# A change to a kernel

A Trainium2 kernel in raw Bass. Each change is traced through the code before it is run; then its result is given, and at the end why.

## The inputs

From the reference program:

~~~python
kernel_name = 'mk_adaln_d1_jaxref_r4_b2df3d'
~~~

The reference program's inputs, by name, type and shape:

~~~text
L0_attn_x: float32 [2, 2048, 256]
L0_attn_Wq: float32 [256, 256]
L0_attn_bq: float32 [256]
L0_attn_Aq: float32 [8, 256]
L0_attn_Bq: float32 [256, 8]
L0_attn_Wk: float32 [256, 256]
L0_attn_bk: float32 [256]
L0_attn_Ak: float32 [8, 256]
L0_attn_Bk: float32 [256, 8]
L0_attn_Wv: float32 [256, 256]
L0_attn_bv: float32 [256]
L0_attn_Av: float32 [8, 256]
L0_attn_Bv: float32 [256, 8]
L0_attn_Wo: float32 [256, 256]
L0_attn_bo: float32 [256]
L0_attn_Ao: float32 [8, 256]
L0_attn_Bo: float32 [256, 8]
L0_ffn_gate_w: float32 [8, 256]
L0_ffn_shared_gate: float32 [512, 256]
L0_ffn_shared_up: float32 [512, 256]
L0_ffn_shared_down: float32 [256, 512]
L0_ffn_r_gate: float32 [8, 512, 256]
L0_ffn_r_up: float32 [8, 512, 256]
L0_ffn_r_down: float32 [8, 256, 512]
L0_c: float32 [2, 256]
L0_wmod: float32 [256, 1536]
~~~

## The kernel

This version passes the check below. Parts that the changes do not touch are left out, as marked.

~~~python
from contextlib import ExitStack
import numpy as np
import concourse.bass as bass
from concourse import mybir
F32 = mybir.dt.float32
BF16 = mybir.dt.bfloat16
U32 = mybir.dt.uint32
ALU = mybir.AluOpType
ACT = mybir.ActivationFunctionType
AX = mybir.AxisListType
P = 128
B, S, D = 2, 2048, 256
H, DH = 16, 16
R = 8
LORA_SCALE = 2.0
F, E = 512, 8
T = B * S
HALF = D // P
FC = F // P
CH = 512
NCH = T // CH
CPB = S // CH
TPC = CH // P
NT = T // P
KT = S // P
NH = B * H
NTILE = NT + E - 1
NSLOT = NTILE * P
ZERO = 3
EPS = 1e-5
AHEAD = 2
HROWS = 4 * DH
LROWS = 2 * DH
HT = KT // 2
HS = S // 2
PAIRS = HT * CPB
LEAD = 12
UNITS = 2 * PAIRS
STACK = 16 * 8
LOWS = 16 * 6
MROWS = LOWS + 16 * 4
UQ = 2 * D // P
EARLY = 2 * CPB
SLOTS = 6
BESIDE = 8
TAGS = 4
XW = D + TAGS
RING = 3
TURN_AT = 2
NSC = 4
NX = 4
NB = 3
# ... lines 53 to 58 stand in the diff
class Region:
    def __init__(self, nc, start, end):
        self.nc, self.at, self.end = nc, start, end
    def __call__(self, name, shape, dt=F32):
        size = int(np.prod(shape[1:])) * (2 if dt == BF16 else 4)
        t = self.nc.alloc_sbuf_tensor_at(name, shape, dt, offset=self.at)
        self.at += -(-size // 32) * 32
        assert self.at <= self.end, name
        return t
class Steps:
    def __init__(self, eng, sem):
        self.eng, self.sem, self.count, self.loop = eng, sem, 0, None
    def __call__(self, ins):
        ins.then_inc(self.sem, 1)
        self.count += 1
        self.eng.wait_ge(self.sem, self.count if self.loop is None else self.loop + self.count)
    def turns(self, index, per):
        self.loop, self.first = index * per, self.count
    def close(self, trips, per):
        assert self.count == self.first + per, (self.count, self.first, per)
        self.count, self.loop = self.first + trips * per, None
class Ring:
    def __init__(self):
        self.place, self.released = {}, []
        count = {"dve": 0, "act": 0}
        for n in range(NH + 1):
            for m in range(PAIRS if n < NH else 0):
                for u in range(2):
                    self.add((n, m, u), "dve", count)
                if n and m == TURN_AT:
                    self.add((n - 1, "turned"), "act", count)
        self.add((NH - 1, "turned"), "act", count)
        self.total = count
    def add(self, what, engine, count):
        self.place[what] = len(self.released)
        count[engine] += 1
        self.released.append((engine, count[engine]))
    def bank(self, what):
        return 4 + self.place[what] % RING
    def made(self, what):
        return self.place[what] + 1
    def taken(self, what):
        return self.released[self.place[what]][1]
def buffers(name, shape, dt, region, n=2):
    return [region(f"{name}{i}", shape, dt) for i in range(n)]
def block_kernel(nc, io, out):
    with ExitStack() as ctx:
        def sem(name):
            return ctx.enter_context(nc.semaphore(name))
        ps = ctx.enter_context(nc.psum_tensor("ps", [P, 8, 512], F32))
        def scratch(name, shape, dt=F32):
            return nc.dram_tensor(name, shape, dt, kind="Internal").ap()
        qk_dram = scratch("qk_parts", (2, 3, B * D, S), BF16)
        o_dram = scratch("head_out", (NH, P, CH))
        rl_dram = scratch("inverse_sums", (NH * CPB, CH))
        n2_dram = scratch("n2_rows", (NCH, P, TPC, D))
        mod_dram = scratch("ffn_modulation", (B, 2, D))
        x1_dram = scratch("x1_rows", (NCH, P, TPC, D))
        xg_dram = scratch("biased_rows", (CPB, P, TPC, D))
        x2_dram = scratch("x2_rows", (T + P, D))
        xs_dram = scratch("sorted_in", (NSLOT, XW))
        top = nc.sbuf_usable_end // 32 * 32
        queries_at = top - NB * 2 * 2 * HS
        expert_bytes = E * 4 * (2 * HALF * F + FC * D)
        experts_at = top - expert_bytes
        held = Region(nc, -(-nc.sbuf_base // 32) * 32, experts_at)
        ident = held("ident", [P, P])
        eps = held("eps", [P, 1])
        woT = held("woT", [P, HALF, D])
        gateT = held("gateT", [P, HALF, E])
        rowmod = held("rowmod", [P, B, 4, D])
        gbo = held("gbo", [P, B, D])
        colffn = held("colffn", [P, B, 2, HALF])
        wgT = held("wgT", [P, HALF, F])
        wuT = held("wuT", [P, HALF, F])
        wdT = held("wdT", [P, FC, D])
        ones = held("ones", [P, P])
        zero_row = held("zero_row", [P, XW])
        sums = held("sums", [P, CH])
        tags = held("tags", [P, NT + 1, TAGS])
        iotas = held("iotas", [P, E + NT + NTILE])
        stage_at = held.at
        r = Region(nc, stage_at, experts_at)
        v_all = r("v_all", [P, NT, D])
        order = ((NH - 2) % NB, (NH - 3) % NB, (NH - 1) % NB)
        vs = {n: r(f"vs{n}", [P, KT, 32]) for n in order[:2]}
        k_high, k_low = {}, {}
        for n in order:
            k_high[n], k_low[n] = r(f"k_high{n}", [P, S], BF16), r(f"k_low{n}", [P, S], BF16)
        vs[order[2]] = r(f"vs{order[2]}", [P, KT, 32])
        mb = buffers("mb", [KT, 2, P], BF16, r, NB)
        head_out = r("head_out_sb", [P, CH])
        prob_at = r.at
        prob = r("prob", [P, 2, S])
        mx = buffers("mx", [P, KT, CPB], F32, r)
        mneg = r("mneg", [P, KT])
        r = Region(nc, queries_at, top)
        q_high = buffers("q_high", [P, HS], BF16, r, NB)
        q_low = buffers("q_low", [P, HS], BF16, r, NB)
        r = Region(nc, experts_at, queries_at)
        cT = r("cT", [P, HALF, B])
        cS = r("cS", [P, HALF, B])
        cB = r("cB", [P, HALF, B, P])
        wmod = r("wmod", [P, HALF, 6 * D])
        wT = r("wT", [P, 4, HALF, D])
        wqkv = r("wqkv", [P, 3, HALF, D])
        bqk = r("bqk", [P, 4])
        bqk_in = r("bqk_in", [P, 4])
        bv_row = r("bv_row", [P, D])
        bo_row = r("bo_row", [P, D])
        colmod = r("colmod", [P, 2, HALF, B])
        gtmp_at = r.at
        x_t = [v_all[:, KT + TPC * g:KT + TPC * (g + 1), :] for g in range(CPB)]
        x_t += [t[:] for t in buffers("x_t", [P, TPC, D], F32, r, CPB)]
        hT = buffers("hT", [P, HALF, CH], F32, r)
        qf = buffers("qf", [P, CH], F32, r, UQ)
        parts = buffers("parts", [P, 3, CH], BF16, r, SLOTS)
# ... lines 176 to 181 stand in the diff
        gtmp = Region(nc, gtmp_at, queries_at)("gtmp", [P, 2, B, 2, D])
        r = Region(nc, prob_at, experts_at)
        rest = buffers("rest", [P, CH], F32, r, UQ)
        adapters_at = r.at
        loA = r("loA", [R, 4, D])
        loB = r("loB", [R, 4, D])
        r = Region(nc, adapters_at, experts_at)
        hT += [r(f"hT{n}", [P, HALF, CH]) for n in range(2, CPB)]
        r = Region(nc, experts_at, top)
        rgT = r("rgT", [P, E, HALF, F])
        ruT = r("ruT", [P, E, HALF, F])
        rdT = r("rdT", [P, E, FC, D])
        late_at = experts_at - 4 * (P + NT * E)
        r = Region(nc, late_at, experts_at)
        before = r("before", [P, P])
        logits = r("logits", [P, NT, E])
        down_at = top - E * 4 * FC * D
        up_at = down_at - E * 4 * HALF * F
        r = Region(nc, up_at, down_at)
        l_in = buffers("l_in", [P, HALF, CH], F32, r, CPB)
        o_in = buffers("o_in", [P, HALF, CH], F32, r, CPB)
        xg = buffers("xg", [P, TPC, D], F32, Region(nc, down_at, queries_at), CPB)
        o_first = buffers("o_first", [P, HALF, CH], F32, Region(nc, stage_at, stage_at + 4 * KT * D), CPB)
        r = Region(nc, stage_at, late_at)
        h2T = r("h2T", [P, HALF, T])
        after_h2T = r.at
        xg += [r(f"xg{g}", [P, TPC, D]) for g in range(CPB, NCH)]
        n2 = buffers("n2", [P, TPC, D], F32, r, NN2)
        after_n2 = r.at
        sgate = buffers("sgate", [P, CH], F32, r)
        hid = [r("hid0", [P, FC, CH])]
        onehot = r("onehot", [P, NT, E])
        ra = r("ra", [P, NT, E])
        rb = r("rb", [P, NT, E])
        rt = r("rt", [P, NT, E])
        rmax = r("rmax", [P, NT])
        rix = r("rix", [P, NT])
        slot = r("slot", [P, NT], U32)
        cmp8 = r("cmp8", [P, E, NT])
        segs = r("segs", [P, 4, E])
        tcmp = r("tcmp", [P, NTILE, E])
        tile_f = r("tile_f", [P, NTILE])
        tile_e = r("tile_e", [P, NTILE], U32)
        cix = buffers("cix", [P, 1], U32, r, NX)
        stats2 = buffers("stats2", [P, TPC, 6], F32, r)
        mv2 = r("mv2", [P, NCH, TPC, 2])
        std2 = r("std2", [P, NCH, TPC])
        shift2 = r("shift2", [P, NCH, TPC])
        xs = [r("xs0", [P, XW])]
        eout = buffers("eout", [P, D], F32, Region(nc, after_n2, after_n2 + 2 * 4 * CH), NX)
        r = Region(nc, after_h2T, after_n2)
        xr = buffers("xr", [P, TPC, D], F32, r)
        hid.append(r("hid1", [P, FC, CH]))
        ymod = r("ymod", [P, TPC, D])
        sc_x = buffers("sc_x", [P, XW], F32, r, NSC)
        xs += [r(f"xs{n}", [P, XW]) for n in range(1, NX)]
        r = Region(nc, stage_at, after_h2T)
        xsT = buffers("xsT", [P, HALF, P], F32, r)
        esig = buffers("esig", [P, FC, P], F32, r)
        ehT = buffers("ehT", [P, FC, P], F32, r)
        x2_in = buffers("x2_in", [P, D], F32, r, NX)
        gsel = buffers("gsel", [P, D], F32, r)
        gate_w = buffers("gate_w", [P, HALF, F], F32, r)
        up_w = buffers("up_w", [P, HALF, F], F32, r)
        block = ctx.enter_context(nc.Block())
        s_chain = {e: sem(f"chain_{e}") for e in ("dve", "pool")}
        s_hold = sem("s_hold")
        s_eps = sem("s_eps")
        s_adapters = sem("s_adapters")
        s_const = sem("s_const")
        s_bv = sem("s_bv")
        s_wT = sem("s_wT")
        s_wT_late = sem("s_wT_late")
        s_wmod = sem("s_wmod")
# ... lines 256 to 261 stand in the diff
        s_weff = sem("s_weff")
        s_mrow = sem("s_mrow")
        s_mcol = sem("s_mcol")
        s_colmod = sem("s_colmod")
        s_mod = sem("s_mod")
        s_gates = sem("s_gates")
        s_x = [sem(f"s_xload{g}") for g in range(NCH)]
        s_var = sem("s_var")
        s_std = sem("s_std")
        s_norm = sem("s_norm")
        s_xn_free = sem("s_xn_free")
        s_hT = sem("s_hT")
        s_unit = sem("s_unit")
        s_qbank_free = sem("s_qbank_free")
        s_rest = sem("s_rest")
        s_mid = sem("s_mid")
        s_qf_free = sem("s_qf_free")
        s_parts = [sem(f"s_parts{o}") for o in range(SLOTS)]
        s_v = sem("s_v")
        s_vbank_free = sem("s_vbank_free")
        s_stack = [sem(f"s_stack{p}") for p in range(NB)]
        s_stack_first = sem("s_stack_first")
        s_rows = sem("s_rows")
        s_ones = sem("s_ones")
        s_vs = sem("s_vs")
        s_max = sem("s_max")
        s_ring = sem("s_ring")
        s_turned = sem("s_turned")
        s_mb = sem("s_mb")
        s_neg = sem("s_neg")
        s_mrows = [sem(f"s_mrows{p}") for p in range(NB)]
        s_score = sem("s_score")
        s_exp_free = sem("s_exp_free")
        s_prob_free = sem("s_prob_free")
        s_head = sem("s_head")
        s_hstore = sem("s_hstore")
        s_expert = sem("s_expert")
        s_expert_late = sem("s_expert_late")
        s_zero = sem("s_zero")
        s_sums = sem("s_sums")
        s_rl = sem("s_rl")
        s_rlst = sem("s_rlst")
        s_wo = sem("s_wo")
        s_modst = sem("s_modst")
        s_colffn = sem("s_colffn")
        s_xin = sem("s_xin")
        s_xb = sem("s_xb")
        s_xgst = sem("s_xgst")
        s_xg = sem("s_xg")
        s_oin = sem("s_oin")
        s_on = sem("s_on")
        s_olast = [sem(f"s_olast{c}") for c in range(CPB)]
        s_onlast = sem("s_onlast")
        s_op = sem("s_op")
        s_x1 = sem("s_x1")
        s_x1st = sem("s_x1st")
        s_var2 = sem("s_var2")
        s_std2 = sem("s_std2")
        s_shift2 = sem("s_shift2")
        s_n2 = sem("s_n2")
        s_n2st = [sem(f"s_n2st{u}") for u in range(NN2)]
        s_n2T = sem("s_n2T")
        s_h2T = sem("s_h2T")
        s_lgp = sem("s_lgp")
        s_lg = sem("s_lg")
        s_before = sem("s_before")
        s_oh = sem("s_oh")
        s_rank = sem("s_rank")
        s_route = sem("s_route")
        s_sig = sem("s_sig")
        s_scaled = sem("s_scaled")
        s_shifted = sem("s_shifted")
        s_scx = [sem(f"s_scx{u}") for u in range(NSC)]
        s_scat = [sem(f"s_scat{u}") for u in range(NSC)]
        s_xr = [sem(f"s_xr{u}") for u in range(2)]
        s_gu = sem("s_gu")
        s_silu = sem("s_silu")
        s_gu_free = sem("s_gu_free")
        s_y = sem("s_y")
        s_x2 = sem("s_x2")
        s_x2st = [sem(f"s_x2st{u}") for u in range(2)]
        s_xs = [sem(f"s_xs{u}") for u in range(NX)]
        s_xsc = sem("s_xsc")
        s_xs_free = sem("s_xs_free")
        s_xsT = sem("s_xsT")
        s_egate = sem("s_egate")
        s_eup = sem("s_eup")
        s_esig = sem("s_esig")
        s_ehT = sem("s_ehT")
        s_gate_w = sem("s_gate_w")
        s_up_w = sem("s_up_w")
        s_ey = sem("s_ey")
        s_eout = sem("s_eout")
        s_sel = sem("s_sel")
        s_ix = sem("s_ix")
        s_x2in = [sem(f"s_x2in{u}") for u in range(NX)]
        s_out = sem("s_out")
        s_ost = [sem(f"s_ost{u}") for u in range(NX)]
# ... lines 360 to 366 stand in the diff
        rows = lambda dram, t, n: dram[bass.ds(t * P, n * P), :].rearrange("(t p) d -> p t d", p=P)
        def root(act, g, n=1):
            act.wait_ge(s_var, g + n)
            act.activation(std[:, g:g + n, :], mv[:, g:g + n, :, 1], ACT.Sqrt, bias=eps[:, 0:1]).then_inc(s_std, n)
        def moments(dve, step, g):
            dve.wait_ge(s_x[g], 16)
            for t in range(TPC):
                st = dve.bn_stats(stats[g % 2][:, t, :], x_t[g][:, t, :])
            step(st)
            hold(dve)
            for t in range(TPC):
                a = dve.bn_aggr(mv[:, g, t, :], stats[g % 2][:, t, :])
            a.then_inc(s_var, 1)
        def normalize(dve, step, g):
            dve.wait_ge(s_std, g + 1)
            step(dve.reciprocal(std[:, g, :], std[:, g, :]))
            for t in range(TPC):
                a = dve.tensor_scalar(x_t[g][:, t, :], x_t[g][:, t, :], mv[:, g, t, 0:1], std[:, g, t:t + 1],
                                      ALU.subtract, ALU.mult)
            a.then_inc(s_norm, 1)
        def load_rows(eng, g):
            eng.dma_start(x_t[g], rows(io["x"], g * TPC, TPC)).then_inc(s_x[g], 16)
        def parts_stored(eng, units):
# ... lines 390 to 395 stand in the diff
                sp.dma_start(dst[:], src).then_inc(s_const, 16)
            sp.dma_start(wT[:, 0:2], io["wT"][:, 0:2]).then_inc(s_wT, 16)
            load_rows(sp, 1)
            load_rows(sp, 2)
            sp.dma_start(wT[:, 2:4], io["wT"][:, 2:4]).then_inc(s_wT_late, 16)
            load_rows(sp, 3)
            dst, src = first_loads[-1]
            sp.dma_start(dst[:], src).then_inc(s_bv, 16)
            for g in range(CPB, NCH):
                load_rows(sp, g)
            sp.dma_start(wmod[:, :, 512:], io["wmod"][:, :, 512:]).then_inc(s_wrow, 16)
        def setup_scalar(act):
# ... lines 408 to 416 stand in the diff
        def adapt(pe, first):
            for m in range(first, first + 2):
                for k in range(HALF):
                    mm = pe.matmul(ps[:, 4 + m, k * D:(k + 1) * D], loA[:, m, k * P:(k + 1) * P], loB[:, m, :],
                                   start=True, stop=True)
            mm.then_inc(s_lora, 1)
        def turn_chunk(pe, g):
            pe.wait_ge(s_norm, g + 1)
            wait(pe, s_hT, g)
            for k in range(HALF):
                for t in range(TPC):
# ... lines 428 to 436 stand in the diff
                for k in range(HALF):
# ... lines 438 to 445 stand in the diff
                for m in range(first, first + 2):
                    dst = wqkv[:, m] if m < 3 else woT[:]
                    w = dve.scalar_tensor_tensor(dst.rearrange("p k d -> p (k d)"), ps[:, 4 + m, :], LORA_SCALE,
                                                 wT[:, m].rearrange("p k d -> p (k d)"), ALU.mult, ALU.add)
                w.then_inc(s_weff, 1)
            step(dve.memset(eps[:], EPS))
            dve.memset(ones[:], 1.0)
            step(dve.memset(zero_row[:, 0:D], 0.0))
# ... lines 454 to 470 stand in the diff
            effective(2)
            dve.wait_ge(s_csilu, 1)
            dve.tensor_copy(cB[:], cS[:].unsqueeze(3).to_broadcast([P, HALF, B, P])).then_inc(s_crow, 1)
        def scale_modulation(pool, step):
            pool.wait_ge(s_mod, 4)
            step(pool.tensor_scalar(rowmod[:, :, 2, :], rowmod[:, :, 2, :], 1.0, None, ALU.add))
        def gate(pool, step, v):
            g, mag, sign = rowmod[:, :, v, :], gtmp[:, 0, :, v // 3, :], gtmp[:, 1, :, v // 3, :]
            step(pool.tensor_scalar(sign, g, 0.0, 2.0, ALU.is_ge, ALU.mult))
            step(pool.tensor_scalar(sign, sign, -1.0, None, ALU.add))
            step(pool.tensor_tensor(mag, sign, g, ALU.mult))
            step(pool.tensor_scalar(mag, mag, 0.25, None, ALU.max))
            step(pool.tensor_tensor(g, sign, mag, ALU.mult))
        def gate_bias(pool):
            pool.tensor_tensor(gbo[:], rowmod[:, :, 0, :], bo_row[:].unsqueeze(1).to_broadcast([P, B, D]),
                               ALU.mult).then_inc(s_gates, 1)
            pool.wait_ge(s_gates, 1)
        def project_sync(sp):
            def store(g, *which):
                for o in which:
                    n, half = unit(g, o), o % 2
                    sp.wait_ge(s_qf_free, UQ + n + 1)
                    dst = qk_dram[o // 2].rearrange("s (b c) t -> c s b t", b=B)
                    b, j = g // CPB, g % CPB
                    sp.dma_start(dst[half * P:(half + 1) * P, :, b:b + 1, j * CH:(j + 1) * CH].squeeze(2),
                                 parts[n % SLOTS][:]).then_inc(s_parts[n % SLOTS], 16)
            for g in range(CPB):
                store(g, 0, 2)
            parts_stored(sp, EARLY)
            stack_high(sp, (0, 0), 0)
            store(0, 1)
            store(0, 3)
            stack_low(sp, (0, 0), 0)
            store(1, 1)
            stack_low(sp, (0, 0), 1)
            store(1, 3)
            stack_high(sp, (0, 1), 0)
            store(2, 1)
            stack_high(sp, (0, 1), 1)
            store(2, 3)
            stack_low(sp, (0, 1), 0)
            store(3, 1)
            stack_low(sp, (0, 1), 1)
            store(3, 3)
            for dst, src in late_loads:
                sp.dma_start(dst[:], src).then_inc(s_late, 16)
            for g in range(CPB, NCH - 1):
                store(g, *range(UQ))
            store(NCH - 1, 0, 1)
            maxima(sp, (0, 0))
            store(NCH - 1, 2, 3)
        def project_tensor(pe):
            pe.sem_inc(s_v, 1)
            def qk(g, o, pair=None):
                n = unit(g, o)
                pe.wait_ge(s_qbank_free, n + 1)
                for k in range(HALF):
                    if k and pair is not None:
                        max_pair(pe, (0, 0), pair)
                    mm = pe.matmul(ps[:, 2 + n % 2, :], wqkv[:, o // 2, k, (o % 2) * P:(o % 2 + 1) * P],
                                   hT[g % CPB][:, k, :], start=(k == 0), stop=(k == 1))
                mm.then_inc(s_unit, 1)
            def modulation(c):
                wait(pe, s_mod, c - 1)
                for k in range(HALF):
                    mm = pe.matmul(ps[:, c % 2, :], cB[:, k, c // 2, :],
                                   wmod[:, k, (c % 2 + 1) * 512:(c % 2 + 2) * 512], start=(k == 0), stop=(k == 1))
                mm.then_inc(s_mrow, 1)
            def v(g, half):
                pe.wait_ge(s_vbank_free, 2 * g + half + 1)
                for c in range(2):
                    t = 2 * half + c
                    for k in range(HALF):
                        mm = pe.matmul(ps[:, 7, c * D:(c + 1) * D], hT[g % CPB][:, k, t * P:(t + 1) * P],
                                       wqkv[:, 2, k, :], start=(k == 0), stop=(k == 1))
# ... lines 546 to 556 stand in the diff
                    turn_chunk(pe, CPB)
                for i in range(2):
                    qk(g, 1 + 2 * i)
                    v(g, i)
            for g in range(CPB, NCH - 1):
                turn_chunk(pe, g + 1)
                pe.wait_ge(s_hT, g + 1)
                for i in range(2):
                    m = 10 * (g - CPB) + 5 * i
                    qk(g, 2 * i, m)
                    max_pair(pe, (0, 0), m + 1)
                    qk(g, 2 * i + 1, m + 2)
                    max_pair(pe, (0, 0), m + 3)
                    v(g, i)
                    max_pair(pe, (0, 0), m + 4)
            g = NCH - 1
            pe.wait_ge(s_hT, NCH)
            pe.wait_ge(s_crow, 1)
            pe.wait_ge(s_wrow, 16)
            qk(g, 0)
            max_pair(pe, (0, 0), PAIRS - 2)
            modulation(0)
            max_pair(pe, (0, 0), PAIRS - 1)
            qk(g, 1)
            max_pair(pe, (0, 1), 0)
            v(g, 0)
            max_pair(pe, (0, 1), 1)
            modulation(1)
            max_pair(pe, (0, 1), 2)
            turn_maxima(pe, (0, 0))
            qk(g, 2)
            max_pair(pe, (0, 1), 3)
            modulation(2)
            max_pair(pe, (0, 1), 4)
            qk(g, 3)
            max_pair(pe, (0, 1), 5)
            v(g, 1)
            max_pair(pe, (0, 1), 6)
            modulation(3)
            max_pair(pe, (0, 1), 7)
        def project_scalar(act):
            act.sem_inc(s_qbank_free, AHEAD)
            for o in range(SLOTS):
                act.sem_inc(s_parts[o], 16)
            act.wait_ge(s_colmod, 1)
            def modulate(g):
                act.wait_ge(s_xn_free, g + 1)
                wait(act, s_v, 1 + 2 * (g - CPB + 1))
                b = g // CPB
                for k in range(HALF):
                    a = act.activation(hT[g % CPB][:, k, :], ps[:, k, :], ACT.Identity,
                                       bias=colmod[:, 0, k, b:b + 1], scale=colmod[:, 1, k, b:b + 1])
                a.then_inc(s_hT, 1)
            def take(g, o):
                n = unit(g, o)
                slot, bank, scale = n % UQ, 2 + n % 2, 0.25 if o < 2 else 1.0
                act.wait_ge(s_unit, n + 1)
                act.wait_ge(s_qf_free, n + 1)
                act.activation(qf[slot][:], ps[:, bank, :], ACT.Identity, bias=bqk[:, o:o + 1], scale=scale)
                act.wait_ge(s_parts[n % SLOTS], 16 * (n // SLOTS + 1))
                act.activation(parts[n % SLOTS][:, 0, :], ps[:, bank, :], ACT.Identity, bias=bqk[:, o:o + 1],
                               scale=scale).then_inc(s_qbank_free, 1)
            def take_modulation(c):
                act.wait_ge(s_mrow, c + 1)
                act.copy(rowmod[:].rearrange("p b v d -> p (b v d)")[:, c * 512:(c + 1) * 512],
                         ps[:, c % 2, :]).then_inc(s_mod, 1)
            def middle(n):
                act.wait_ge(s_rest, n + 1)
# ... lines 625 to 639 stand in the diff
            root(act, CPB, NCH - CPB)
            for g in range(CPB):
                if g == CPB - 1:
                    modulate(CPB)
                take(g, 1)
                if g:
                    middle(unit(g - 1, 3))
                take(g, 3)
                middle(unit(g, 1))
                if g == 0:
                    parts_stored(act, EARLY)
                    stack_high(act, (0, 0), 1, s_stack_first)
            for g in range(CPB, NCH - 1):
                modulate(g + 1)
                for o in range(UQ):
                    take(g, o)
                    middle(unit(g, o) - 1)
            for o in range(UQ):
                take(NCH - 1, o)
                middle(unit(NCH - 1, o) - 1)
                take_modulation(o)
                if o == 1:
                    take_turned(act, 0)
            middle(UQ * NCH - 1)
        V_AFTER = {10 * (g - CPB) + 5 * i + 3: (g, i) for g in range(CPB, NCH - 1) for i in range(2)}
        def project_vector(dve, step):
            dve.sem_inc(s_vbank_free, 1)
            def v(g, half):
                dve.wait_ge(s_v, 2 * g + half + 2)
                dve.tensor_tensor(v_all[:, TPC * g + 2 * half:TPC * g + 2 * half + 2, :],
                                  ps[:, 7, :].rearrange("p (c d) -> p c d", d=D),
                                  bv_row[:].unsqueeze(1).to_broadcast([P, 2, D]), ALU.add).then_inc(s_vbank_free, 1)
            for g in range(CPB, NCH):
                moments(dve, step, g)
            dve.wait_ge(s_bv, 16)
            for g in range(2):
                v(g, 0)
                normalize(dve, step, CPB + 2 * g)
                v(g, 1)
                normalize(dve, step, CPB + 2 * g + 1)
            for g in range(2, CPB):
                v(g, 0)
                v(g, 1)
            for m in range(PAIRS):
                reduce_pair(dve, (0, 0), m)
                if m in V_AFTER:
                    v(*V_AFTER[m])
            for m in range(BESIDE):
                reduce_pair(dve, (0, 1), m)
                if m == 0:
                    negate(dve, 0)
                    v(NCH - 1, 0)
                if m == 5:
                    v(NCH - 1, 1)
        def fill_ones(pool, step, p):
            for u in range(2):
                step(pool.memset(k_low[p][u * HROWS + LROWS:u * HROWS + LROWS + 2, :], 1.0))
        def project_gpsimd(pool, step):
            pool.sem_inc(s_qf_free, UQ)
            for p in range(NB):
                pool.sem_inc(s_mrows[p], 64)
                step(pool.memset(vs[p][:], 0.0))
                step(pool.memset(vs[p][:, :, DH:DH + 1], 1.0))
            fill_ones(pool, step, 0)
            pool.sem_inc(s_rows, 1)
            def remainder(n):
                pool.wait_ge(s_qbank_free, AHEAD + n + 1)
                pool.tensor_tensor(rest[n % UQ][:], qf[n % UQ][:], parts[n % SLOTS][:, 0, :],
                                   ALU.subtract).then_inc(s_rest, 1)
            def last_part(n):
                pool.wait_ge(s_mid, n + 1)
                pool.tensor_tensor(parts[n % SLOTS][:, 2, :], rest[n % UQ][:], parts[n % SLOTS][:, 1, :],
                                   ALU.subtract).then_inc(s_qf_free, 1)
            remainder(0)
            for n in range(1, EARLY):
                remainder(n)
                last_part(n - 1)
            last_part(EARLY - 1)
            for n in range(EARLY, UQ * NCH):
                remainder(n)
# ... lines 720 to 753 left out
        def stack_high(eng, h, u, done=None):
# ... lines 755 to 757 left out
            for part in range(2):
                at = slice(u * HROWS + part * LROWS, u * HROWS + (part + 1) * LROWS)
                eng.dma_start(q_high[p][at, :], q_parts[0:2, mine, u * HS:(u + 1) * HS]).then_inc(done, 16)
                eng.dma_start(k_high[p][at, :], k_parts[part:part + 1].to_broadcast([2, B * D, S])[:, mine, :]
# ... lines 762 to 783 left out
        def attend_sync(sp):
# ... lines 785 to 796 left out
            def prepare(n):
# ... lines 798 to 800 left out
                if n == X_AT:
                    sp.wait_ge(s_modst, 16)
                    for b in range(B):
# ... lines 804 to 806 left out
                    for c in range(CPB):
                        sp.dma_start(xg[c][:], rows(io["x"], (CPB + c) * TPC, TPC)).then_inc(s_xin, 16)
# ... lines 809 to 812 left out
                if n == XB_AT + 1:
                    sp.wait_ge(s_xgst, 16 * CPB)
                    for c in range(CPB):
                        sp.dma_start(xg[c][:], rows(io["x"], c * TPC, TPC)).then_inc(s_xin, 16)
# ... lines 817 to 842 left out
            for dst, name in ((wgT, "wgT"), (wuT, "wuT"), (wdT, "wdT")):
                sp.dma_start(dst[:], io[name]).then_inc(s_shared, 16)
# ... lines 845 to 867 left out
        def turn_maxima(pe, h):
# ... lines 869 to 871 left out
            pe.transpose(ps[0:KT, ring.bank(what), 0:P], mneg[:, :], ident[:]).then_inc(s_max, 1)
# ... lines 873 to 952 left out
        def attend_scalar(act):
            act.sem_inc(s_exp_free, AHEAD)
            act.sem_inc(s_hstore, 16)
            act.activation(std[:, 0, 0:1], eps[:, 0:1], ACT.Exp)
# ... lines 957 to 985 left out
        def attend_gpsimd(pool, step):
            pool.wait_ge(s_late, 16 * len(late_loads))
            pool.tensor_copy(zero_row[:, D:XW], tags[:, NT, :]).then_inc(s_ones, 1)
# ... lines 989 to 991 left out
            def zero(piece):
                pool.dma_start(padded[:, bass.ds(piece * ZERO, ZERO), :],
                               zero_row[:].unsqueeze(1).to_broadcast([P, ZERO, XW])).then_inc(s_zero, 16)
# ... lines 995 to 1000 left out
            def following(n):
# ... lines 1002 to 1004 left out
                if i < E and u == 0:
                    pool.dma_start(rgT[:, bass.ds(i, 1)], io["rgT"][:, bass.ds(i, 1)]).then_inc(s_expert, 16)
# ... lines 1007 to 1014 left out
            pool.dma_start(x2_dram[T:T + P, :], zero_row[:, 0:D]).then_inc(s_zero, 16)
# ... lines 1016 to 1021 left out
            for b in reversed(range(B)):
                pool.tensor_tensor((woT, woT1)[b][:], woT[:], rowmod[:, b, 0, :].unsqueeze(1).to_broadcast(
                    [P, HALF, D]), ALU.mult).then_inc(s_wo, 1)
                pool.wait_ge(s_wo, B - b)
# ... lines 1026 to 1051 left out
        def merge_sync(sp):
# ... lines 1053 to 1076 left out
            sp.dma_start(before[:], io["before"]).then_inc(s_before, 16)
# ... lines 1078 to 1083 left out
            for e in range(E):
                sp.dma_start(ruT[:, e:e + 1], io["ruT"][:, e:e + 1]).then_inc(s_expert_late, 16)
            for e in range(E):
                sp.dma_start(rdT[:, e:e + 1], io["rdT"][:, e:e + 1]).then_inc(s_expert_late, 16)
# ... lines 1088 to 1102 left out
        def route_ranks(pe):
            pe.wait_ge(s_before, 16)
            pe.wait_ge(s_oh, 1)
            for k, counted in enumerate((before, ones)):
# ... lines 1107 to 1110 left out
        def merge_tensor(pe):
            pe.wait_ge(s_late, 16 * len(late_loads))
            pe.wait_ge(s_wo, B)
# ... lines 1114 to 1126 left out
            def turn(g):
                pe.wait_ge(s_n2, g + 1)
                wait(pe, s_h2T, g)
                for k in range(HALF):
                    for t in range(TPC):
                        mm = pe.transpose(ps[:, 2 + k, t * P:(t + 1) * P], n2[g % NN2][:, t, k * P:(k + 1) * P],
                                          ident[:])
# ... lines 1134 to 1202 left out
        def merge_scalar(act):
            act.sem_inc(s_lg, 1)
            def root2(g):
                act.wait_ge(s_var2, g + 1)
                act.activation(std2[:, g, :], mv2[:, g, :, 1], ACT.Sqrt, bias=eps[:, 0:1]).then_inc(s_std2, 1)
# ... lines 1208 to 1214 left out
            def take(g):
                act.wait_ge(s_n2T, g + 1)
                b = g // CPB
                for k in range(HALF):
                    a = act.activation(h2T[:, k, g * CH:(g + 1) * CH], ps[:, 2 + k, :], ACT.Identity,
                                       bias=colffn[:, b, 0, k:k + 1], scale=colffn[:, b, 1, k:k + 1])
                a.then_inc(s_h2T, 1)
# ... lines 1222 to 1225 left out
            act.activation(std[:, 0, 0:1], eps[:, 0:1], ACT.Sqrt)
            act.wait_ge(s_colffn, 16 * 4 * B)
# ... lines 1228 to 1231 left out
            take(0)
            root2(2)
            normalize2(2)
            take(1)
# ... lines 1236 to 1238 left out
            for g in range(4, NCH):
                take(g - 2)
# ... lines 1241 to 1244 left out
            take(6)
            take_logits(5)
            shared_silu(act, 0, 1)
            take(7)
# ... lines 1249 to 1380 left out
        def shared_silu(act, g, fc):
            act.wait_ge(s_gu, FC * g + fc + 1)
            act.wait_ge(s_gu_free, FC * g + fc + 1)
            act.activation(sgate[fc % 2][:], ps[:, GATE_BANK[fc % 2], :], ACT.Silu).then_inc(s_silu, 1)
# ... lines 1385 to 1389 left out
        def shared_vector(dve, step):
# ... lines 1391 to 1410 left out
            residual(NCH - 2, 0, NCH // 2 - 1, B - 1)
            return lambda: residual(NCH - 1, 1, NCH // 2 - 1, B - 1)
# ... lines 1413 to 1418 left out
        def turns(eng, turn, lead, step=None):
# ... lines 1420 to 1447 left out
        def routed_tensor(pe):
            pe.wait_ge(s_expert, 16 * E)
            pe.wait_ge(s_expert_late, 32 * E)
            def turn_in(k):
                pe.wait_ge(s_xsc, tnum(k) + 1)
                wait(pe, s_xsT, tnum(k))
                for c in range(HALF):
                    mm = pe.transpose(ps[:, 0, c * P:(c + 1) * P], xs[tbuf(k)][:, c * P:(c + 1) * P], ident[:])
# ... lines 1456 to 1495 left out
        def routed_scalar(act):
            def silu(k):
# ... lines 1498 to 1500 left out
                act.activation(esig[u][:].rearrange("p c n -> p (c n)"), ps[:, egate_bank(k), :],
                               ACT.Silu).then_inc(s_esig, 1)
# ... lines 1503 to 1518 left out
        def routed_vector(dve, step, last_residual):
# ... lines 1520 to 1545 left out
            def take(k):
                dve.wait_ge(s_ey, tnum(k) + 1)
                dve.wait_ge(s_sel, tnum(k) + 1)
                dve.wait_ge(s_ix, tnum(k) + 1)
                dve.tensor_tensor(eout[tbuf(k)][:], ps[:, 6 + pair(k), 0:D], gsel[pair(k)][:],
                                  ALU.mult).then_inc(s_eout, 1)
# ... lines 1552 to 1556 left out
            def turn(k):
# ... lines 1558 to 1567 left out
                if this:
                    take(this)
# ... lines 1570 to 1639 left out
def laid_out(a):
# ... lines 1641 to 1648 left out
    return {
        "x": at("x").reshape(T, D),
        "cT": a["L0_c"].T.reshape(HALF, P, B).transpose(1, 0, 2),
        "wmod": a["L0_wmod"].reshape(HALF, P, 6 * D).transpose(1, 0, 2),
        "loA": np.stack([at("A" + n) for n in names], 1),
        "loB": np.stack([at("B" + n).T for n in names], 1),
# ... lines 1655 to 1665 left out
        "ident": np.eye(P, dtype=np.float32),
        "before": np.triu(np.ones((P, P), np.float32), 1),
# ... lines 1668 to 1671 left out
def kernel(**inputs):
# ... lines 1673 to 1675 left out
    arrays, io = {}, {}
    for name, a in laid_out({k: np.asarray(v) for k, v in inputs.items()}).items():
        a = np.ascontiguousarray(a)
        arrays["in_" + name] = a
        io[name] = nc.dram_tensor("in_" + name, a.shape, mybir.dt.from_np(a.dtype), kind="ExternalInput").ap()
    out = nc.dram_tensor("out", (T + P, D), F32, kind="ExternalOutput").ap()
    block_kernel(nc, io, out)
    got = run_bass_kernel_spmd(nc, [arrays], core_ids=[0]).results[0]["out"]
    return got[:T].reshape(B, S, D)
~~~

## The check

Each version is built for the chip and then run in the instruction-level simulator with its race detector on. The run must end, and the outputs must be finite and agree with the reference within bounds. A version can fail by a data race, a semaphore race, a deadlock, NaN or inf, wrong values, a read of memory that it has not written, or a refusal by the build. The simulator fills memory that was never written with NaN and refuses most reads of bytes that still belong to an earlier tile. The race detector takes semaphore waits and drains, with what follows from them, as order. Queue order serves between TensorE's matmuls and transposes, except in the row-tile case below; on another engine it does not order a compute instruction's write after an earlier compute instruction's read, whatever the distance. It also counts as data races, when nothing orders them, two engines on one PSUM bank and 32-partition quadrant, reads included; two matmuls from different row tiles of one tiling mode into one bank and quadrant; and two Pool instructions in which different Q7 cores both read or both write the same 16 partitions, the cores being counted from each operand's start partition. A wait on an engine's compute instruction covers its earlier compute instructions. Most reads of SBUF or PSUM bytes last written under another tensor's name are refused, padding included.

## Change 1, to the kernel above

~~~diff
--- before.py
+++ after.py
@@ -53,6 +53,7 @@
 NN2 = 3
 X_AT, XB_AT = 2, 4
 FIRST_AT, NEXT_AT = 17, 24
+WARM = 5
 def wait(eng, semaphore, n):
     if not isinstance(n, int) or n > 0:
         eng.wait_ge(semaphore, n)
@@ -176,6 +177,7 @@
         stats = buffers("stats", [P, TPC, 6], F32, r)
         mv = r("mv", [P, NCH, TPC, 2])
         std = r("std", [P, NCH, TPC])
+        junk = r("junk", [P, 2])
         r = Region(nc, r.at, queries_at)
         turned_sb = r("turned_sb", [KT, P])
         woT1 = r("woT1", [P, HALF, D])
@@ -256,6 +258,7 @@
         s_wrow = sem("s_wrow")
         s_late = sem("s_late")
         s_shared = sem("s_shared")
+        s_cT = sem("s_cT")
         s_csilu = sem("s_csilu")
         s_crow = sem("s_crow")
         s_lora = sem("s_lora")
@@ -360,7 +363,7 @@
         def hold(eng):
             eng.sem_inc(s_hold, 1)
         adapters = [(loA, io["loA"]), (loB, io["loB"])]
-        first_loads = [(cT, io["cT"]), (ident, io["ident"]),
+        first_loads = [(ident, io["ident"]),
                        (bqk_in, io["bqk"]), (bv_row, io["bv"].partition_broadcast(P))]
         late_loads = [(bo_row, io["bo"].partition_broadcast(P)), (gateT, io["gateT"]), (tags, io["tags"]),
                       (iotas, io["iotas"])]
@@ -390,6 +393,7 @@
             for slot in range(SLOTS):
                 eng.wait_ge(s_parts[slot], 16 * ((units - slot + SLOTS - 1) // SLOTS + 1))
         def setup_sync(sp):
+            sp.dma_start(cT[:], io["cT"]).then_inc(s_cT, 16)
             for dst, src in adapters:
                 sp.dma_start(dst[:], src).then_inc(s_adapters, 16)
             for dst, src in first_loads[:-1]:
@@ -408,9 +412,11 @@
             load_rows(act, 0)
             act.dma_start(wmod[:, :, 0:512], io["wmod"][:, :, 0:512]).then_inc(s_wmod, 16)
             act.wait_ge(s_eps, 1)
+            act.activation(junk[:, 0:1], eps[:, 0:1], ACT.Silu)
+            act.wait_ge(s_cT, 16)
+            act.activation(cS[:], cT[:], ACT.Silu).then_inc(s_csilu, 1)
+            act.activation(junk[:, 1:2], eps[:, 0:1], ACT.Sqrt)
             root(act, 0)
-            act.wait_ge(s_const, 16 * (len(first_loads) - 1))
-            act.activation(cS[:], cT[:], ACT.Silu).then_inc(s_csilu, 1)
             root(act, 1)
         def unit(g, o):
             return 2 * g + o // 2 if g < CPB and o % 2 == 0 else EARLY + 2 * g + o // 2 if g < CPB else UQ * g + o
@@ -428,9 +434,11 @@
                     mm = pe.transpose(ps[:, k, t * P:(t + 1) * P], x_t[g][:, t, k * P:(k + 1) * P], ident[:])
             mm.then_inc(s_xn_free, 1)
         def setup_tensor(pe):
+            pe.wait_ge(s_eps, 1)
+            for n in range(WARM):
+                pe.matmul(ps[:, 3, 0:D], ones[:], zero_row[:, 0:D], start=True, stop=True)
             pe.wait_ge(s_adapters, 16 * len(adapters))
             adapt(pe, 0)
-            pe.wait_ge(s_const, 16 * (len(first_loads) - 1))
             pe.wait_ge(s_wmod, 16)
             pe.wait_ge(s_csilu, 1)
             for v in range(2 * HALF):
@@ -438,8 +446,8 @@
                     mm = pe.matmul(ps[:, 2, v * B:(v + 1) * B], wmod[:, k, v * P:(v + 1) * P], cS[:, k, :],
                                    start=(k == 0), stop=(k == 1))
             mm.then_inc(s_mcol, 1)
+            pe.wait_ge(s_const, 16 * (len(first_loads) - 1))
             turn_chunk(pe, 0)
-            adapt(pe, 2)
         def setup_vector(dve, step):
             def effective(first):
                 dve.wait_ge(s_lora, first // 2 + 1)
@@ -454,17 +462,15 @@
             dve.sem_inc(s_eps, 1)
             moments(dve, step, 0)
             normalize(dve, step, 0)
+            dve.wait_ge(s_wT, 16)
+            effective(0)
+            dve.wait_ge(s_mcol, 1)
+            step(dve.tensor_copy(colmod[:].rearrange("p v k b -> p (v k b)"), ps[:, 2, 0:2 * HALF * B]))
             dve.wait_ge(s_const, 16 * (len(first_loads) - 1))
             dve.tensor_scalar(bqk[:, 0:2], bqk_in[:, 0:2], 0.25, None, ALU.mult)
             dve.tensor_copy(bqk[:, 2:4], bqk_in[:, 2:4])
-            dve.wait_ge(s_wT, 16)
-            effective(0)
-            moments(dve, step, 1)
-            dve.wait_ge(s_mcol, 1)
-            step(dve.tensor_copy(colmod[:].rearrange("p v k b -> p (v k b)"), ps[:, 2, 0:2 * HALF * B]))
             dve.tensor_scalar(colmod[:, 1], colmod[:, 1], 1.0, None, ALU.add).then_inc(s_colmod, 1)
-            normalize(dve, step, 1)
-            for g in range(2, CPB):
+            for g in range(1, CPB):
                 moments(dve, step, g)
                 normalize(dve, step, g)
             dve.wait_ge(s_wT_late, 16)
@@ -546,11 +552,12 @@
                 mm.then_inc(s_v, 1)
             pe.wait_ge(s_weff, 1)
             for g in range(CPB):
+                pe.wait_ge(s_hT, g + 1)
+                qk(g, 0)
                 if g + 1 < CPB:
                     turn_chunk(pe, g + 1)
-                pe.wait_ge(s_hT, g + 1)
-                qk(g, 0)
                 qk(g, 2)
+            adapt(pe, 2)
             pe.wait_ge(s_weff, 2)
             for g in range(CPB):
                 if g == CPB - 1:
@@ -625,15 +632,13 @@
                 act.copy(parts[n % SLOTS][:, 1, :], rest[n % UQ][:]).then_inc(s_mid, 1)
             modulate(0)
             for g in range(CPB):
-                if not g:
-                    root(act, 2)
+                if g < 2:
+                    root(act, 2 + g)
+                take(g, 0)
                 if g + 1 < CPB:
                     modulate(g + 1)
-                take(g, 0)
                 if g:
                     middle(2 * g - 1)
-                else:
-                    root(act, 3)
                 take(g, 2)
                 middle(2 * g)
             middle(EARLY - 1)
~~~

### Trace

1. The diff, hunk by hunk.
- Constant `WARM = 5`.
- New SBUF tensor `junk` [P, 2] after `std`; `turned_sb` and `woT1` move up.
- New semaphore `s_cT`.
- `cT` leaves `first_loads`, which now holds three entries, so `s_const` targets become 32.
- `setup_sync` loads `cT` first, on `s_cT`.
- `setup_scalar`: a Silu into `junk[:, 0:1]`, a wait on `s_cT`, Silu into `cS`, a Sqrt into `junk[:, 1:2]`, then `root(act, 0)`.
- `setup_tensor`: five matmuls into bank 3 after `s_eps`; the `s_const` wait moves to just before `turn_chunk(pe, 0)`; `adapt(pe, 2)` is removed.
- `setup_vector`: `effective(0)` and the `colmod` copy move up; moments and normalize for chunks 1 to 3 become one loop.
- `project_tensor`: `qk(g, 0)` goes before `turn_chunk(pe, g + 1)`; `adapt(pe, 2)` now stands after the first loop.
- `project_scalar`: the order of `root`, `take` and `modulate` changes.

2. Space for `junk`. The region runs from `experts_at` to `queries_at`: 98304 - 12288 = 86016 bytes. Small tensors up to `colmod`: 32+32+2048+12288+8192+6144+32+32+1024+1024+32 = 30880. Adding `x_t` 16384, `hT` 8192, `qf` 8192 and `parts` 18432 gives 82080. Adding `stats` 192, `mv` 256, `std` 128, `junk` 32, `turned_sb` 512 and `woT1` 2048 gives 85248. It fits with 768 bytes left. Nobody reads `junk`, and its two writes touch different bytes. Both precede `root(act, 0)`, whose `s_std` increment covers them. The printed names give about 152 semaphores against the 256 on the core, of which some are reserved.

3. Is `cT` loaded before use? ACT does `act.wait_ge(s_cT, 16)`, and the only increment is one DMA of 16. `cT` is read only by that Silu. This closes.

4. Are `ones` and `zero_row[:, 0:D]` written before the warm matmuls? DVE issues `dve.memset(ones[:], 1.0)`, then `step(dve.memset(zero_row[:, 0:D], 0.0))`, then `dve.sem_inc(s_eps, 1)`. The step waits for the second memset, and a wait on a compute instruction covers earlier compute instructions of that engine. PE waits for `s_eps`. Bank 3 next takes `qk` unit 1 with `start=True` on the same engine, and no other engine has touched it. Both operands are fp32, with 256 columns, inside one bank. Sound.

5. The `s_const` waits. Sync issues `ident` and `bqk_in` on it: 32. PE waits for 32 before the transposes read `ident`. DVE waits for 32 before reading `bqk_in`. ACT lost its wait, but in the printed lines it reads only `cT`, `eps` and `mv` there, each with its own wait. `bqk` is read by ACT after `s_colmod`; that increment sits on the DVE instruction after both `bqk` writes. The `colmod` copy is stepped before the in-place add. All of these close.

6. Can the reordered startup stall? PE: warm, `adapt(0)` (`s_lora` 1), `colmod` matmuls after `s_csilu` (`s_mcol` 1), then `turn_chunk(0)` after `s_norm` 1. DVE: moments 0, normalize 0 with `s_std` 1, `effective(0)` with `s_lora` 1, `s_mcol` 1, then chunk 1 needs `s_std` 2, which `root(act, 1)` in ACT's setup supplies. ACT then does `modulate(0)`, `root(2)` with `s_var` 3 from `moments(2)`, and `take(0, 0)`. `take(0, 0)` needs `s_unit` 1, and PE now issues `qk(0, 0)` right after `s_hT` 1. At g=1, `root(3)` needs `s_var` 4, which follows normalize 2 and `s_std` 3. At g=3 there is no further turn. No cycle appears.

7. Banks 0 and 1 under the new order: `turn_chunk(g+1)` still has `wait(pe, s_hT, g+1)`, so ACT has finished reading them. `take` unit 0 reads bank 2 after `s_unit`, and `qk` waits on `s_qbank_free`. The bank-2 `colmod` read precedes `s_colmod`, which precedes `s_hT` 1 and so `qk(0, 0)`. Closed.

8. PSUM of the moved `adapt(pe, 2)`: banks 6 and 7. `effective(2)` waits for `s_lora` 2, and PE then waits for `s_weff` 2 before `v` uses bank 7. DVE reaches that point after normalize 3, which PE's first loop needs and gets. The banks and the counts hold.

9. SBUF of the moved `adapt(pe, 2)`: does `loA` still hold its data that late? The layout says `adapters_at = r.at`, `loA = r("loA", [R, 4, D])`, `loB = r("loB", [R, 4, D])`, and then `r = Region(nc, adapters_at, experts_at)` with `hT += [r(f"hT{n}", [P, HALF, CH]) for n in range(2, CPB)]`. `loA` takes 4·256·4 = 4096 bytes per partition on partitions 0 to 7, and `loB` the next 4096. `hT2` takes 2·512·4 = 4096 bytes from the same `adapters_at` on all 128 partitions, and `hT3` the next 4096. So `hT2` covers `loA` exactly and `hT3` covers `loB` exactly.

10. Who writes `hT2` and `hT3`, and when? ACT's `modulate(2)` is issued in the g=1 trip and writes `hT[2]`, which is `hT2`; `modulate(3)` in the g=2 trip writes `hT3`. Their gate is `s_xn_free` 3 and 4. Formerly `adapt(pe, 2)` followed `turn_chunk(pe, 0)` on the PE queue, ahead of the transposes that raise `s_xn_free` to 3, so both adapter reads were covered. Now PE's loop runs g=0..3 first: at g=2 it waits for `s_hT` 3, and at g=3 for `s_hT` 4. Only then does `adapt(pe, 2)` issue `loA[:, m, k * P:(k + 1) * P]` and `loB[:, m, :]` for m=2 and 3. Both tensors have been fully overwritten on partitions 0 to 7.

11. Is this a race instead? PE has waited for `s_hT` 4, which covers both ACT writes, so write and read are ordered. The adapters were loaded before `adapt(0)` by `s_adapters` 32, and ACT's writes follow PE's `s_xn_free`, so those pairs are ordered too. No reload of `loA` or `loB` is added. What remains is a read, under the names `loA` and `loB`, of bytes last written as `hT2` and `hT3`. It holds on every schedule. Without a name check it would put wrong weights into `wqkv[:, 2]` and `woT`.

12. Weighing: the warm matmuls, `junk`, `s_cT` and the reordered waits all close. The fault is the late `adapt(pe, 2)` reading overlaid memory. It is certain, and comes before any output is compared. The forecast is a refused read of another tensor's data.

Verdict before the run: it reads memory that it has not written, or goes out of bounds (chance of passing: 3 in 100).

### Result

The version read memory that it had not written, or went out of bounds.

~~~text
RuntimeError: Attempt to read data for sbuf tensor loA_127 (id: 84) accessed memory that's potentially conflicting with
  - hT2_129 (line 65, 
~~~

## Trying a fix

Steps 9 and 10 found this. The refused read is that of loA_127, and hT2_129 is the overlay holding its bytes; the message is cut after "line 65,". The repair is to issue both adapter reads before turn_chunk(pe, 2), whose increment makes s_xn_free 3 and admits modulate(2).

~~~diff
--- before.py
+++ after.py
@@ -558,5 +558,6 @@
                     turn_chunk(pe, g + 1)
                 qk(g, 2)
-            adapt(pe, 2)
+                if g == 0:
+                    adapt(pe, 2)
             pe.wait_ge(s_weff, 2)
             for g in range(CPB):
~~~

Both adapter reads now precede the transposes that raise s_xn_free to 3, so ACT's writes of hT2 and hT3 follow them. The call adds no wait; s_lora still reaches 2, and banks 6 and 7 are unused until s_weff 2. Chunk 0 still projects first. What stays open is a fault elsewhere in the reordered startup, hidden by the refusal; the recounted waits show none. Chance of passing: 90 in 100.

The patched version passed the check.

The pass confirms that both adapter reads now precede their overwriting; nothing was run on a chip. The patch cures the fault and adds no wait. It gives up the late place of `adapt(pe, 2)`, whose matmuls now stand ahead of `qk(1, 0)` on PE's queue. In the g=1 trip, just before `turn_chunk(pe, g + 1)`, would also do. No run tested the other hunks one by one.

## Why change 1 failed

The deciding rule, that most reads of SBUF or PSUM bytes last written under another tensor's name are refused, is the checker's and stands in its description. Before the change, the place of `adapt(pe, 2)` right after `turn_chunk(pe, 0)` protected these lines. By the code's layout a chip would be harmed too (not run): `wqkv[:, 2]` and `woT` would get adapter products made from activations.

The trace in hindsight. The verdict before the run was right. Steps 9 and 10 decided it, and both hold. Step 11's question, race or stale read, is settled by the message, which reports a conflicting read. The pass of the patched version, which keeps the warm matmuls, `junk`, `s_cT` and the rest of the new startup order, agrees with steps 2 to 7 as far as the simulator goes. For step 8 it shows the banks and counts only with the adapter matmuls at their earlier place.

To carry over. When a change moves a late reader of startup data down its queue, look up which tensors are laid over that data's address, and check that their first writers still wait for the moved read itself or for something ordered after it.
